# Semaphore groups written out as classes, and the hi/lo split of the next sequence's normalised activations repositioned within the Vector engine's attention slot

A Trainium2 kernel in raw Bass, reviewed for correctness before it was run.

## The reference

~~~python
import numpy as np
import jax
import jax.numpy as jnp
def _softmax(x, axis=-1):
    return jax.nn.softmax(x, axis=axis)
def _gelu(x):
    return jax.nn.gelu(x, approximate=True)
def _silu(x):
    return jax.nn.silu(x)
def _sigmoid(x):
    return jax.nn.sigmoid(x)
def _layernorm(x, axis=-1, eps=1e-05):
    m = jnp.mean(x, axis=axis, keepdims=True)
    v = jnp.var(x, axis=axis, keepdims=True)
    return (x - m) / jnp.sqrt(v + eps)
def _scatter_add(tgt, idx, src, axis=0):
    return tgt.at[idx].add(src)
def _segment_sum(src, seg, n):
    return jax.ops.segment_sum(src, seg, n)
kernel_name = 'mk_xattn_seq_d1_seqx_r4_9772ff'
def setup_inputs(seed: int=0):
    np.random.seed(seed)
    _w = jnp.asarray
    def _rec_inputs():
        import jax
        import jax.numpy as jnp
        _rk = jax.random.key(seed)
        x = 7.22e-05 + 1 * jax.random.normal(jax.random.fold_in(_rk, 1), (16, 256, 256), jnp.float32)
        _lenS = 256 - jax.random.randint(jax.random.fold_in(_rk, 7), (16,), 0, max(1, 256 // 4) + 1, jnp.int32)
        _lenS2 = 256 - jax.random.randint(jax.random.fold_in(_rk, 8), (16,), 0, max(1, 256 // 4) + 1, jnp.int32)
        _ctx_768P = jax.random.normal(jax.random.fold_in(_rk, 11), (16, 16, 192), jnp.float32)
        _ctx_768c = jax.random.dirichlet(jax.random.fold_in(_rk, 511), 0.3 * jnp.ones((16,), jnp.float32), (16, 256))
        _ctx_768t = jnp.einsum('bsk,bkd->bsd', _ctx_768c, _ctx_768P)
        _ctx_768t = _ctx_768t * jax.lax.rsqrt(jnp.mean(jnp.square(_ctx_768t)) + 1e-12) * 0.953939
        ctx_768 = -0.00055796 + 0.999787 * (_ctx_768t + 0.3 * jax.random.normal(jax.random.fold_in(_rk, 611), (16, 256, 192), jnp.float32))
        return (x, ctx_768)
    x, ctx_768 = _rec_inputs()
    def _L0_xattn_setup():
        import jax, jax.numpy as jnp
        import numpy as np
        D_MODEL = 256
        D_COND = 192
        N_HEADS = 16
        D_HEAD = 64
        D_ATTN = N_HEADS * D_HEAD
        D_FF = 4 * D_MODEL
        def _layernorm(x, g, b, eps=1e-05):
            mu = jnp.mean(x, axis=-1, keepdims=True)
            var = jnp.var(x, axis=-1, keepdims=True)
            return (x - mu) * jax.lax.rsqrt(var + eps) * g + b
        def _attention(xq, xkv, wq, wk, wv, wo, bo):
            B, S, _ = xq.shape
            T = xkv.shape[1]
            q = (xq @ wq).reshape(B, S, N_HEADS, D_HEAD)
            k = (xkv @ wk).reshape(B, T, N_HEADS, D_HEAD)
            v = (xkv @ wv).reshape(B, T, N_HEADS, D_HEAD)
            scale = D_HEAD ** (-0.5)
            attn = jnp.einsum('bihd,bjhd->bhij', q, k) * scale
            attn = jax.nn.softmax(attn, axis=-1)
            out = jnp.einsum('bhij,bjhd->bihd', attn, v).reshape(B, S, D_ATTN)
            return out @ wo + bo
        key = jax.random.key(seed)
        ks = jax.random.split(key, 16)
        B, S, T = (8, 256, 64)
        n = jax.random.normal
        inp = {'x': n(ks[0], (B, S, D_MODEL), jnp.float32), 'cond_emb': n(ks[1], (B, T, D_COND), jnp.float32), 'ln1_g': jnp.ones((D_MODEL,), jnp.float32), 'ln1_b': jnp.zeros((D_MODEL,), jnp.float32), 'ln2_g': jnp.ones((D_MODEL,), jnp.float32), 'ln2_b': jnp.zeros((D_MODEL,), jnp.float32), 'ln3_g': jnp.ones((D_MODEL,), jnp.float32), 'ln3_b': jnp.zeros((D_MODEL,), jnp.float32), 'sa_wq': n(ks[2], (D_MODEL, D_ATTN), jnp.float32) * D_MODEL ** (-0.5), 'sa_wk': n(ks[3], (D_MODEL, D_ATTN), jnp.float32) * D_MODEL ** (-0.5), 'sa_wv': n(ks[4], (D_MODEL, D_ATTN), jnp.float32) * D_MODEL ** (-0.5), 'sa_wo': n(ks[5], (D_ATTN, D_MODEL), jnp.float32) * D_ATTN ** (-0.5), 'sa_bo': jnp.zeros((D_MODEL,), jnp.float32), 'ca_wq': n(ks[6], (D_MODEL, D_ATTN), jnp.float32) * D_MODEL ** (-0.5), 'ca_wk': n(ks[7], (D_COND, D_ATTN), jnp.float32) * D_COND ** (-0.5), 'ca_wv': n(ks[8], (D_COND, D_ATTN), jnp.float32) * D_COND ** (-0.5), 'ca_wo': n(ks[9], (D_ATTN, D_MODEL), jnp.float32) * D_ATTN ** (-0.5), 'ca_bo': jnp.zeros((D_MODEL,), jnp.float32), 'ff_w1': n(ks[10], (D_MODEL, 2 * D_FF), jnp.float32) * D_MODEL ** (-0.5), 'ff_b1': jnp.zeros((2 * D_FF,), jnp.float32), 'ff_w2': n(ks[11], (D_FF, D_MODEL), jnp.float32) * D_FF ** (-0.5), 'ff_b2': jnp.zeros((D_MODEL,), jnp.float32)}
        return inp
    _L0_xattn_all = _L0_xattn_setup()
    _L0_xattn_in = {k: v for k, v in _L0_xattn_all.items() if k in ('ln1_g', 'ln1_b', 'ln2_g', 'ln2_b', 'ln3_g', 'ln3_b', 'sa_wq', 'sa_wk', 'sa_wv', 'sa_wo', 'sa_bo', 'ca_wq', 'ca_wk', 'ca_wv', 'ca_wo', 'ca_bo', 'ff_w1', 'ff_b1', 'ff_w2', 'ff_b2')}
    del _L0_xattn_all
    return {'x': x, 'ctx_768': ctx_768, 'L0_xattn_ln1_g': _L0_xattn_in['ln1_g'], 'L0_xattn_ln1_b': _L0_xattn_in['ln1_b'], 'L0_xattn_ln2_g': _L0_xattn_in['ln2_g'], 'L0_xattn_ln2_b': _L0_xattn_in['ln2_b'], 'L0_xattn_ln3_g': _L0_xattn_in['ln3_g'], 'L0_xattn_ln3_b': _L0_xattn_in['ln3_b'], 'L0_xattn_sa_wq': _L0_xattn_in['sa_wq'], 'L0_xattn_sa_wk': _L0_xattn_in['sa_wk'], 'L0_xattn_sa_wv': _L0_xattn_in['sa_wv'], 'L0_xattn_sa_wo': _L0_xattn_in['sa_wo'], 'L0_xattn_sa_bo': _L0_xattn_in['sa_bo'], 'L0_xattn_ca_wq': _L0_xattn_in['ca_wq'], 'L0_xattn_ca_wk': _L0_xattn_in['ca_wk'], 'L0_xattn_ca_wv': _L0_xattn_in['ca_wv'], 'L0_xattn_ca_wo': _L0_xattn_in['ca_wo'], 'L0_xattn_ca_bo': _L0_xattn_in['ca_bo'], 'L0_xattn_ff_w1': _L0_xattn_in['ff_w1'], 'L0_xattn_ff_b1': _L0_xattn_in['ff_b1'], 'L0_xattn_ff_w2': _L0_xattn_in['ff_w2'], 'L0_xattn_ff_b2': _L0_xattn_in['ff_b2']}
def reference(x, ctx_768, L0_xattn_ln1_g, L0_xattn_ln1_b, L0_xattn_ln2_g, L0_xattn_ln2_b, L0_xattn_ln3_g, L0_xattn_ln3_b, L0_xattn_sa_wq, L0_xattn_sa_wk, L0_xattn_sa_wv, L0_xattn_sa_wo, L0_xattn_sa_bo, L0_xattn_ca_wq, L0_xattn_ca_wk, L0_xattn_ca_wv, L0_xattn_ca_wo, L0_xattn_ca_bo, L0_xattn_ff_w1, L0_xattn_ff_b1, L0_xattn_ff_w2, L0_xattn_ff_b2):
    import jax
    import jax.numpy as jnp
    def _L0_xattn_ref(x, cond_emb, ln1_g, ln1_b, ln2_g, ln2_b, ln3_g, ln3_b, sa_wq, sa_wk, sa_wv, sa_wo, sa_bo, ca_wq, ca_wk, ca_wv, ca_wo, ca_bo, ff_w1, ff_b1, ff_w2, ff_b2):
        import jax, jax.numpy as jnp
        import numpy as np
        D_MODEL = 256
        D_COND = 192
        N_HEADS = 16
        D_HEAD = 64
        D_ATTN = N_HEADS * D_HEAD
        D_FF = 4 * D_MODEL
        def _layernorm(x, g, b, eps=1e-05):
            mu = jnp.mean(x, axis=-1, keepdims=True)
            var = jnp.var(x, axis=-1, keepdims=True)
            return (x - mu) * jax.lax.rsqrt(var + eps) * g + b
        def _attention(xq, xkv, wq, wk, wv, wo, bo):
            B, S, _ = xq.shape
            T = xkv.shape[1]
            q = (xq @ wq).reshape(B, S, N_HEADS, D_HEAD)
            k = (xkv @ wk).reshape(B, T, N_HEADS, D_HEAD)
            v = (xkv @ wv).reshape(B, T, N_HEADS, D_HEAD)
            scale = D_HEAD ** (-0.5)
            attn = jnp.einsum('bihd,bjhd->bhij', q, k) * scale
            attn = jax.nn.softmax(attn, axis=-1)
            out = jnp.einsum('bhij,bjhd->bihd', attn, v).reshape(B, S, D_ATTN)
            return out @ wo + bo
        h = _layernorm(x, ln1_g, ln1_b)
        x = _attention(h, h, sa_wq, sa_wk, sa_wv, sa_wo, sa_bo) + x
        h = _layernorm(x, ln2_g, ln2_b)
        x = _attention(h, cond_emb, ca_wq, ca_wk, ca_wv, ca_wo, ca_bo) + x
        h = _layernorm(x, ln3_g, ln3_b)
        p = h @ ff_w1 + ff_b1
        a, gate = (p[..., :D_FF], p[..., D_FF:])
        h = a * jax.nn.gelu(gate, approximate=False) @ ff_w2 + ff_b2
        return h + x
    x = _L0_xattn_ref(x, ctx_768, L0_xattn_ln1_g, L0_xattn_ln1_b, L0_xattn_ln2_g, L0_xattn_ln2_b, L0_xattn_ln3_g, L0_xattn_ln3_b, L0_xattn_sa_wq, L0_xattn_sa_wk, L0_xattn_sa_wv, L0_xattn_sa_wo, L0_xattn_sa_bo, L0_xattn_ca_wq, L0_xattn_ca_wk, L0_xattn_ca_wv, L0_xattn_ca_wo, L0_xattn_ca_bo, L0_xattn_ff_w1, L0_xattn_ff_b1, L0_xattn_ff_w2, L0_xattn_ff_b2)
    return x
_drawn_inputs = setup_inputs
def setup_inputs(seed=0):
    import zlib
    import numpy as np
    out = dict(_drawn_inputs(seed))
    spreads = {'L0_xattn_ln1_g': (1.0, 0.2),
     'L0_xattn_ln1_b': (0.0, 0.1),
     'L0_xattn_ln2_g': (1.0, 0.2),
     'L0_xattn_ln2_b': (0.0, 0.361),
     'L0_xattn_ln3_g': (1.0, 0.2),
     'L0_xattn_ln3_b': (0.0, 0.1),
     'L0_xattn_sa_bo': (0.0, 0.1),
     'L0_xattn_ca_bo': (0.0, 0.1),
     'L0_xattn_ff_b1': (0.0, 0.1),
     'L0_xattn_ff_b2': (0.0, 0.1)}
    factors = {}
    for name, (base, spread) in spreads.items():
        noise = np.random.default_rng([zlib.crc32(name.encode()), seed]).standard_normal(out[name].shape)
        drawn = base * np.exp(spread * noise) if base else spread * noise
        out[name] = jnp.asarray(drawn.astype(out[name].dtype))
    for name, factor in factors.items():
        out[name] = (out[name] * factor).astype(out[name].dtype)
    return out
~~~

## The kernel before

This version passed the check below.

~~~python
from contextlib import ExitStack
from types import SimpleNamespace
import concourse.bass as bass
from concourse import mybir
F32 = mybir.dt.float32
F32R = mybir.dt.float32r
ACT = mybir.ActivationFunctionType
ALU = mybir.AluOpType
AX = mybir.AxisListType
P = 128
B, S, D = 16, 256, 256
DC = 192
H, DH = 16, 64
DA = H * DH
FF = 4 * D
KD = D // P
TT = S // P
PAIRS = H // 2
SLOTS = B * PAIRS
UNROLL = 2 * PAIRS
XW = TT * D
SCALE = float(DH) ** -0.5
EPS = 1e-5
CH = 1024
NCH = 6
U1, T1, U2, T2 = range(4)
OWN = (slice(0, 64), slice(64, 128))
OTHER = (slice(64, 128), slice(0, 64))
MROW = (64, 0)
class Slot:
    def __init__(self, J, c, count):
        self.J, self.c, self.count = J, c, count
    def has(self, k):
        return not isinstance(self.J, int) or 0 <= k < self.count
    def wait(self, eng, sem, k, unit=1):
        if isinstance(self.J, int):
            if k > 0:
                eng.wait_ge(sem, k * unit)
        else:
            eng.wait_ge(sem, self.J * unit + k * unit)
    def x_cols(self, seq, n=1):
        if isinstance(self.J, int):
            return slice(seq * XW, (seq + n) * XW)
        return bass.ds(self.J * (XW // PAIRS) + seq * XW, n * XW)
def bounded(nc, J, last):
    return nc.s_assert_within(J, 0, last, skip_runtime_bounds_check_because="the loop's count is fixed")
def run_slots(nc, eng, first, start, last, count, body):
    loops = (count - start) // UNROLL
    while start + loops * UNROLL > count - PAIRS:
        loops -= 1
    for c in range(first, start):
        body(Slot(0, c, count))
    with eng.Fori(0, loops * UNROLL, UNROLL) as J:
        J = bounded(nc, J, (loops - 1) * UNROLL)
        for c in range(start, start + UNROLL):
            body(Slot(J, c, count))
    for c in range(start + loops * UNROLL, last):
        body(Slot(0, c, count))
def block_kernel(nc, x, ctxt, ln1_g, ln1_b, ln2_g, ln2_b, ln3_g, ln3_b, sa_wq, sa_wk, sa_wv, sa_wo,
                 sa_bo, ca_wq, ca_wk, ca_wv, ca_wo, ca_bo, ff_w1, ff_b1, ff_w2, ff_b2, out):
    ctx = ExitStack()
    with ctx:
        def sb(name, shape, dt=F32):
            return ctx.enter_context(nc.sbuf_tensor(name, shape, dt))
        def pb(name, shape):
            return ctx.enter_context(nc.psum_tensor(name, shape, F32))
        def sem(name):
            return ctx.enter_context(nc.semaphore(name))
        WA = sb("WA", [P, NCH, 2, CH], F32R)
        WB = sb("WB", [P, NCH, 2, CH], F32R)
        WOA = sb("WOA", [P, PAIRS, D])
        WOB = sb("WOB", [P, PAIRS, D])
        XR = sb("XR", [P, B * XW])
        RING = sb("RING", [P, 2, 2, 4, S], F32R)
        HT = sb("HT", [P, 2, 2, KD, S], F32R)
        CT = sb("CT", [P, 2, 3, S], F32R)
        VS = sb("VS", [P, TT, H, DH + 1])
        PT = sb("PT", [P, 2, 2 * TT * S])
        XN = sb("XN", [P, XW])
        CX = sb("CX", [P, TT, S])
        MX = sb("MX", [P, TT, P])
        ON = sb("ON", [P, 2, TT, P])
        OT = sb("OT", [P, 2, TT * P])
        STG = sb("STG", [P, CH])
        IDN = sb("IDN", [P, P])
        BOUT = sb("BOUT", [P, 3, D])
        LNG = sb("LNG", [P, 3, 2, KD])
        B1 = sb("B1", [P, 2 * FF // P])
        ST6 = sb("ST6", [P, 4, 6])
        MV = sb("MV", [P, 4, 2])
        VE = sb("VE", [P, 4])
        RSTD = sb("RSTD", [P, 4])
        MHALF = sb("MHALF", [P, 4])
        RDEN = sb("RDEN", [P, 4, 1])
        QKB = pb("QKB", [P, 512])
        VB = pb("VB", [P, 512])
        S1 = pb("S1", [P, 2, 512])
        STB = pb("STB", [P, 2, 512])
        PVB = pb("PVB", [P, 512])
        WOP = pb("WOP", [P, 512])
        d_x = [sem(f"d_x{n}") for n in range(3)]
        d_sm = sem("d_sm")
        d_wA = [sem(f"d_wA{n}") for n in range(3)]
        d_wst = sem("d_wst")
        d_wo = sem("d_wo")
        d_wo2 = sem("d_wo2")
        d_cx = sem("d_cx")
        d_out = sem("d_out")
        s_whi = sem("s_whi")
        s_wlo = sem("s_wlo")
        s_ph = sem("s_ph")
        s_pw = sem("s_pw")
        s_id0 = sem("s_id0")
        s_id = sem("s_id")
        s_ini = sem("s_ini")
        s_rz = sem("s_rz")
        s_ring = sem("s_ring")
        def stages(tag):
            return SimpleNamespace(**{n: sem(f"{n}{tag}") for n in
                                      ("pe_qk", "pe_v", "pe_s1", "pe_st", "pe_pv", "pe_mt", "pe_ot", "pe_wo",
                          "pe_ht", "pe_ct", "act_hi", "act_dup", "act_exp", "act_mt", "act_ot",
                          "act_hf", "act_ch", "dve_lo", "dve_max", "dve_rc", "dve_on", "dve_v",
                          "dve_st", "dve_mv", "dve_xn", "dve_hh", "dve_ht", "dve_cl", "dve_xo",
                          "pl_ve", "pl_rs", "pl_xb")})
        class Phase:
            def __init__(self, n, W, WO, d_wo):
                self.n, self.W, self.WO, self.d_wo = n, W, WO, d_wo
                self.cross = n == 1
                self.sem = stages(f"_{n}")
            def h_passes(self, w, par):
                for k in range(KD):
                    for wp, ap in ((0, 0), (0, 1), (1, 0)):
                        yield self.W[:, w + k, wp, :], HT[:, par, ap, k, :]
            def kv_passes(self, w, par):
                if not self.cross:
                    yield from self.h_passes(w, par)
                    return
                for chunk, wp, tile in ((w, 0, 0), (w, 0, 2), (w, 1, 0), (w + 1, 0, 1), (w + 1, 1, 1)):
                    yield self.W[:, chunk, wp, :], CT[:, par, tile, :]
        ph1 = Phase(0, WA, WOA, d_wo)
        ph2 = Phase(1, WB, WOB, d_wo2)
        def sequence_of(c):
            return c // PAIRS, c % PAIRS, (c // PAIRS) % 2
        def pe_transpose_h(e, sl, a, seq):
            sl.wait(e, a.dve_xn, PAIRS * (seq + 1))
            for k in range(KD):
                for t in range(TT):
                    last = e.transpose(VB[:, k * S + t * P:k * S + (t + 1) * P],
                                       XN[:, t * D + k * P:t * D + (k + 1) * P], IDN[:, :])
            last.then_inc(a.pe_ht, PAIRS)
        def pe_transpose_ctx(e, sl, a, seq):
            sl.wait(e, d_cx, PAIRS * (seq + 1), 4)
            for k in range(2):
                for t in range(TT):
                    last = e.transpose(VB[:, k * S + t * P:k * S + (t + 1) * P],
                                       CX[:, t, k * P:(k + 1) * P], IDN[:, :])
            last.then_inc(a.pe_ct, PAIRS)
        def pe_slot(e, ph, sl):
            a, c = ph.sem, sl.c
            seq, pair, _ = sequence_of(c)
            if sl.has(c + 1):
                nseq, npair, npar = sequence_of(c + 1)
                if npair == 0:
                    sl.wait(e, a.dve_ht, PAIRS * (nseq + 1))
                    if ph.cross:
                        sl.wait(e, a.dve_cl, PAIRS * (nseq + 1))
                sl.wait(e, a.dve_lo, c + 1)
                for m, passes in enumerate((list(ph.h_passes(0, npar)), list(ph.kv_passes(2, npar)))):
                    for n, (w, act) in enumerate(passes):
                        last = e.matmul(QKB[:, m * S:(m + 1) * S], w[:, npair * P:(npair + 1) * P], act,
                                        start=n == 0, stop=n == len(passes) - 1)
                last.then_inc(a.pe_qk, 1)
            if sl.has(c):
                sl.wait(e, a.act_mt, c + 1)
                sl.wait(e, a.dve_lo, c + 1)
                sl.wait(e, a.act_dup, c + 1)
                sl.wait(e, a.act_exp, c)
                r = c % 2
                for i in range(2):
                    for kt in range(TT):
                        o = STB[:, i, kt * S:(kt + 1) * S]
                        e.matmul(o, RING[:, r, i, T1, kt * P:(kt + 1) * P], RING[:, r, i, U1, :],
                                 start=True, stop=False)
                        last = e.matmul(o, RING[:, r, i, T2, kt * P:(kt + 1) * P], RING[:, r, i, U2, :],
                                        start=False, stop=True)
                last.then_inc(a.pe_st, 1)
            def weighted_v(i):
                s = c - 1
                if i == 0:
                    sl.wait(e, a.act_exp, s + 1)
                    sl.wait(e, a.dve_v, s + 2 - s % 2)
                    sl.wait(e, a.dve_on, s)
                for qt in range(TT):
                    o = PVB[:, (qt * 2 + i) * (DH + 1):(qt * 2 + i + 1) * (DH + 1)]
                    for kt in range(TT):
                        q0 = i * 512 + kt * S + qt * P
                        last = e.matmul(o, PT[:, s % 2, q0:q0 + P], VS[:, kt, (s % PAIRS) * 2 + i, :],
                                        start=kt == 0, stop=kt == TT - 1)
                if i == 1:
                    last.then_inc(a.pe_pv, 1)
            if sl.has(c - 1):
                weighted_v(0)
            if pair % 2 == 0 and c >= 0 and sl.has(c):
                par = seq % 2
                sl.wait(e, a.dve_v, c)
                sl.wait(e, a.act_hf, PAIRS * (seq + (2 if pair == 6 and sl.has(c + 8) else 1)))
                if ph.cross:
                    sl.wait(e, a.dve_cl, PAIRS * (seq + (2 if pair >= 4 and sl.has(c + 8) else 1)))
                for t in range(TT):
                    passes = list(ph.kv_passes(4, par))
                    for n, (w, act) in enumerate(passes):
                        last = e.matmul(VB[:, t * S:(t + 1) * S], act[:, t * P:(t + 1) * P],
                                        w[:, pair * P:pair * P + 4 * DH],
                                        start=n == 0, stop=n == len(passes) - 1)
                last.then_inc(a.pe_v, 2)
            if ph.cross and pair == 3 and c >= 0 and sl.has(c + PAIRS):
                sl.wait(e, a.dve_v, c + 1)
                pe_transpose_ctx(e, sl, a, seq + 1)
            if pair == 5 and c >= 0 and sl.has(c + PAIRS):
                sl.wait(e, a.dve_v, c + 1)
                pe_transpose_h(e, sl, a, seq + 1)
            if sl.has(c + 1):
                sl.wait(e, a.act_hi, c + 2)
                sl.wait(e, a.act_mt, c + 1)
                sl.wait(e, a.act_ot, c - 2)
                r = (c + 1) % 2
                for i in range(2):
                    for qt in range(TT):
                        last = e.matmul(S1[:, 1 - i, qt * S:(qt + 1) * S],
                                        RING[OWN[i], r, i, U1, qt * P:(qt + 1) * P],
                                        RING[OWN[i], r, i, T1, :], start=True, stop=True)
                last.then_inc(a.pe_s1, 1)
            if sl.has(c - 1):
                weighted_v(1)
            if sl.has(c - 3):
                s = c - 3
                p = s % PAIRS
                sl.wait(e, a.act_ot, s + 1)
                if p == 0:
                    sl.wait(e, a.dve_xo, s)
                for t in range(TT):
                    last = e.matmul(WOP[:, t * D:(t + 1) * D], OT[:, s % 2, t * P:(t + 1) * P],
                                    ph.WO[:, p, :], start=p == 0 and t == 0, stop=p == PAIRS - 1,
                                    skip_group_check=True)
                last.then_inc(a.pe_wo, 1)
            if sl.has(c - 2):
                s = c - 2
                if sl.has(c + 1):
                    sl.wait(e, a.dve_max, c + 2)
                sl.wait(e, a.dve_on, s + 1)
                for t in range(TT):
                    last = e.transpose(S1[:, 1, t * P:(t + 1) * P], ON[:, s % 2, t, :], IDN[:, :])
                last.then_inc(a.pe_ot, 1)
            if sl.has(c + 1):
                sl.wait(e, a.dve_max, c + 2)
                for t in range(TT):
                    last = e.transpose(S1[:, 0, t * P:(t + 1) * P], MX[:, t, :], IDN[:, :])
                last.then_inc(a.pe_mt, 1)
        def act_gain_bias(e, sl, a, n, seq):
            sl.wait(e, a.pe_ht, PAIRS * (seq + 1))
            for k in range(KD):
                last = e.activation(XN[:, k * S:(k + 1) * S], VB[:, k * S:(k + 1) * S], ACT.Identity,
                                    bias=LNG[:, n, 1, k:k + 1], scale=LNG[:, n, 0, k:k + 1])
            last.then_inc(a.act_hf, PAIRS)
        def act_ctx(e, sl, a, seq):
            sl.wait(e, a.pe_ct, PAIRS * (seq + 1))
            sl.wait(e, a.pe_v, PAIRS * (seq - 1))
            e.activation(CT[:, seq % 2, 0:2, :], VB[:, :].rearrange("p (a s) -> p a s", a=2),
                         ACT.Copy).then_inc(a.act_ch, PAIRS)
        def act_slot(e, ph, sl):
            a, c = ph.sem, sl.c
            seq, pair, _ = sequence_of(c)
            r = (c + 1) % 2
            if sl.has(c + 1):
                sl.wait(e, a.pe_qk, c + 2)
                sl.wait(e, a.pe_st, c)
                for i in range(2):
                    last = e.activation(RING[OWN[i], r, i, U1:T1 + 1, :],
                                        QKB[OWN[i], :].rearrange("p (a s) -> p a s", a=2), ACT.Copy)
                last.then_inc(a.act_hi, 1)
            if sl.has(c):
                sl.wait(e, a.pe_st, c + 1)
                sl.wait(e, a.pe_pv, c - 1)
                e.activation(PT[:, c % 2, :], STB[:, :, :].rearrange("p i n -> p (i n)"), ACT.Exp,
                             scale=SCALE).then_inc(a.act_exp, 1)
            if sl.has(c + 1):
                sl.wait(e, a.act_hi, c + 2)
                for i in range(2):
                    e.activation(RING[OTHER[i], r, i, U1, :], RING[OWN[i], r, i, U1, :].bitcast(F32), ACT.Copy)
                    last = e.activation(RING[OWN[i], r, i, T2, :], RING[OWN[i], r, i, T1, :].bitcast(F32), ACT.Copy)
                last.then_inc(a.act_dup, 1)
            if ph.cross and pair == 3 and c >= 0 and sl.has(c + PAIRS):
                act_ctx(e, sl, a, seq + 1)
            if pair == 5 and c >= 0 and sl.has(c + PAIRS):
                act_gain_bias(e, sl, a, ph.n, seq + 1)
            if sl.has(c - 2):
                s = c - 2
                sl.wait(e, a.pe_ot, s + 1)
                sl.wait(e, a.pe_wo, s - 1)
                e.activation(OT[:, s % 2, :], S1[:, 1, 0:TT * P], ACT.Copy).then_inc(a.act_ot, 1)
            if sl.has(c + 1):
                sl.wait(e, a.pe_mt, c + 2)
                for i in range(2):
                    m = slice(MROW[i], MROW[i] + 1)
                    last = e.activation(RING[m, r, i, U2, :], S1[m, 0, 0:S], ACT.Copy)
                last.then_inc(a.act_mt, 1)
        def x_tile(sl, seq, t):
            if isinstance(sl.J, int):
                return slice(seq * XW + t * D, seq * XW + (t + 1) * D)
            return bass.ds(sl.J * (sl.per * XW // PAIRS) + seq * XW + t * D, D)
        def dve_stats(e, sl, a, seq, per=1, tiles=TT):
            for t in range(tiles):
                last = e.bn_stats(ST6[:, t, :], XR[:, x_tile(sl, per * seq, t)])
            last.then_inc(a.dve_st, PAIRS)
        def dve_await_stats(e, sl, a, seq):
            sl.wait(e, a.dve_st, PAIRS * (seq + 1))
        def dve_aggregate(e, sl, a, seq, tiles=TT):
            for t in range(tiles):
                last = e.bn_aggr(MV[:, t, :], ST6[:, t, :])
            last.then_inc(a.dve_mv, PAIRS)
        def dve_normalize(e, sl, a, seq, per=1, tiles=TT, dest=None):
            sl.wait(e, a.pl_rs, PAIRS * (seq + 1))
            dest = XN if dest is None else dest
            for t in range(tiles):
                last = e.tensor_scalar(dest[:, t * D:(t + 1) * D], XR[:, x_tile(sl, per * seq, t)],
                                       MV[:, t, 0:1], RSTD[:, t:t + 1], ALU.subtract, ALU.mult)
            last.then_inc(a.dve_xn, PAIRS)
        def dve_split_h(e, sl, a, seq):
            sl.wait(e, a.act_hf, PAIRS * (seq + 1))
            sl.wait(e, a.pe_v, PAIRS * (seq - 1))
            sl.wait(e, a.pe_qk, PAIRS * (seq - 1))
            h = XN[:, :].rearrange("p (k s) -> p k s", k=KD)
            e.tensor_copy(HT[:, seq % 2, 0, :, :], h).then_inc(a.dve_hh, PAIRS)
            sl.wait(e, a.dve_hh, PAIRS * (seq + 1))
            e.tensor_tensor(HT[:, seq % 2, 1, :, :], h, HT[:, seq % 2, 0, :, :].bitcast(F32),
                            ALU.subtract).then_inc(a.dve_ht, PAIRS)
        def dve_ctx(e, sl, a, seq):
            sl.wait(e, a.act_ch, PAIRS * (seq + 1))
            ct = seq % 2
            e.tensor_tensor(CT[:, ct, 2, :], VB[:, 0:S], CT[:, ct, 0, :].bitcast(F32), ALU.subtract)
            e.tensor_tensor(CT[64:128, ct, 1, :], VB[64:128, S:2 * S], CT[64:128, ct, 1, :].bitcast(F32),
                            ALU.subtract).then_inc(a.dve_cl, PAIRS)
        def dve_slot(e, ph, sl):
            a, c = ph.sem, sl.c
            seq, pair, _ = sequence_of(c)
            r = (c + 1) % 2
            if pair == 2 and c >= 0 and sl.has(PAIRS * (seq + 1)):
                dve_await_stats(e, sl, a, seq + 1)
            if sl.has(c + 1):
                sl.wait(e, a.act_hi, c + 2)
                for i in range(2):
                    e.tensor_tensor(RING[OWN[i], r, i, U2, :], QKB[OWN[i], 0:S],
                                    RING[OWN[i], r, i, U1, :].bitcast(F32), ALU.subtract)
                    last = e.tensor_tensor(RING[OTHER[i], r, i, T1, :], QKB[OWN[i], S:2 * S],
                                           RING[OWN[i], r, i, T1, :].bitcast(F32), ALU.subtract)
                last.then_inc(a.dve_lo, 1)
            if pair % 2 == 0 and c >= 0 and sl.has(c):
                sl.wait(e, a.pe_v, c + 2)
                sl.wait(e, a.pe_pv, c - 6)
                e.tensor_copy(VS[:, :, 2 * pair:2 * pair + 4, 0:DH],
                              VB[:, :].rearrange("p (t h d) -> p t h d", t=TT, h=4)).then_inc(a.dve_v, 2)
            if ph.cross and pair == 3 and c >= 0 and sl.has(c + PAIRS):
                dve_ctx(e, sl, a, seq + 1)
            if sl.has(c + 1):
                sl.wait(e, a.pe_s1, c + 2)
                sl.wait(e, a.pe_mt, c + 1)
                e.tensor_reduce(MX[:, :, 0:P:64].rearrange("p t i -> p i t"),
                                S1[:, :, :].rearrange("p i (t s) -> p i t s", t=TT),
                                AX.X, ALU.max, negate=True).then_inc(a.dve_max, 1)
            if sl.has(c - 1):
                s = c - 1
                pv = PVB[:, 0:4 * (DH + 1)].rearrange("p (g d) -> p g d", d=DH + 1)
                sl.wait(e, a.pe_pv, s + 1)
                e.reciprocal(RDEN[:, :, :], pv[:, :, DH:DH + 1]).then_inc(a.dve_rc, 1)
                sl.wait(e, a.dve_rc, s + 1)
                sl.wait(e, a.pe_ot, s - 1)
                e.tensor_tensor(ON[:, s % 2, :, :].rearrange("p t (i d) -> p (t i) d", i=2), pv[:, :, 0:DH],
                                RDEN[:, :, :].to_broadcast([P, 4, DH]), ALU.mult).then_inc(a.dve_on, 1)
            if c >= 0 and sl.has(PAIRS * (seq + 1)):
                if pair == 1:
                    dve_stats(e, sl, a, seq + 1)
                if pair == 2:
                    dve_aggregate(e, sl, a, seq + 1)
                if pair == 3:
                    dve_normalize(e, sl, a, seq + 1)
                if pair == 6:
                    dve_split_h(e, sl, a, seq + 1)
            if pair == 2 and c > PAIRS:
                sl.wait(e, a.pe_wo, PAIRS * seq)
                sl.wait(e, a.pl_xb, PAIRS * seq)
                cols = sl.x_cols(seq - 1)
                e.tensor_tensor(XR[:, cols], WOP[:, :], XR[:, cols], ALU.add).then_inc(a.dve_xo, PAIRS)
        def pool_rstd(e, sl, a, seq, tiles=TT):
            sl.wait(e, a.dve_mv, PAIRS * (seq + 1))
            e.tensor_scalar(VE[:, 0:tiles], MV[:, 0:tiles, 1], EPS, None, ALU.add).then_inc(a.pl_ve, PAIRS)
            sl.wait(e, a.pl_ve, PAIRS * (seq + 1))
            e.tensor_tensor(RSTD[:, 0:tiles], VE[:, 0:tiles], MHALF[:, 0:tiles], ALU.pow) \
                .then_inc(a.pl_rs, PAIRS)
        def pool_add_bias(e, sl, a, n, seq, per=1):
            sl.wait(e, a.dve_xn, PAIRS * (seq + 1))
            for t in range(TT * per):
                xt = XR[:, x_tile(sl, per * seq, t)]
                last = e.tensor_tensor(xt, xt, BOUT[:, n, :], ALU.add)
            last.then_inc(a.pl_xb, PAIRS)
        def pool_phase(e, a, n, W, base, count, per=1):
            def step(sl, seq):
                pool_rstd(e, sl, a, seq, TT * per)
                pool_add_bias(e, sl, a, n, seq, per)
            zero = Slot(0, 0, SLOTS)
            zero.per = per
            step(zero, 0)
            first = 1
            if W is not None:
                Wf = W[:, :, :, :].rearrange("p n a c -> p (n a c)")
                with e.Fori(0, NCH * PAIRS, PAIRS) as J:
                    J = bounded(nc, J, (NCH - 1) * PAIRS)
                    sl = Slot(J, 0, SLOTS)
                    sl.per = per
                    step(sl, 1)
                    off = J * (2 * CH // PAIRS)
                    e.wait_ge(d_wst, J * (32 // PAIRS) + 32 * base + 32)
                    e.tensor_copy(Wf[:, bass.ds(off, CH)], STG[:, :]).then_inc(s_ph, PAIRS)
                    e.wait_ge(s_ph, J + PAIRS * base + PAIRS)
                    e.tensor_tensor(Wf[:, bass.ds(off + CH, CH)], STG[:, :],
                                    Wf[:, bass.ds(off, CH)].bitcast(F32), ALU.subtract).then_inc(s_pw, 1)
                first += NCH
            with e.Fori(0, (count - first) * PAIRS, PAIRS) as J:
                J = bounded(nc, J, (count - first - 1) * PAIRS)
                sl = Slot(J, 0, SLOTS)
                sl.per = per
                step(sl, first)
        NCK = B // 2
        FU = NCK * PAIRS
        CW = 2 * S
        fs = SimpleNamespace(**{n: sem(f"{n}_f") for n in
                                ("pe_f1", "pe_f2", "pe_ht", "act_g", "act_hf", "dve_hf", "dve_hh", "dve_hl",
                          "dve_st", "dve_mv", "dve_xn", "dve_ch", "dve_ht", "dve_xo",
                          "pl_ve", "pl_rs", "pl_xb")})
        FHT = RING[:, :, :, :, :].rearrange("p r i u s -> p (r i u s)") \
            .rearrange("p (r a k s) -> p r a k s", r=2, a=2, k=KD)
        FH = HT[:, :, :, :, :].rearrange("p r a k s -> p (r a k s)") \
            .rearrange("p (r a s) -> p r a s", r=2, a=2)
        FG = PT[:, 0, :].rearrange("p (r s) -> p r s", r=2)
        FV = PT[:, 1, :].rearrange("p (r s) -> p r s", r=2)
        FXN = VS[:, :, :, :].rearrange("p t h d -> p (t h d)")[:, 0:2 * XW]
        AG = (S1, STB)
        TB = (PVB, WOP)
        OB = (QKB, VB)
        def w1(k, part, col):
            return WA[:, 2 * k + col // CH, part, col % CH:col % CH + P]
        def w2(f, part):
            return WA[:, 4 + f // 4, part, (f % 4) * D:(f % 4 + 1) * D]
        def pe_ffn_h(e, sl, chunk):
            sl.wait(e, fs.dve_xn, PAIRS * (chunk + 1))
            sl.wait(e, fs.act_hf, PAIRS * chunk)
            for k in range(KD):
                for t in range(2 * TT):
                    last = e.transpose(TB[k][:, t * P:(t + 1) * P], FXN[:, t * D + k * P:t * D + (k + 1) * P],
                                       IDN[:, :])
            last.then_inc(fs.pe_ht, PAIRS)
        def pe_ffn(e, sl):
            c = sl.c
            chunk, f = c // PAIRS, c % PAIRS
            if sl.has(c):
                if f == 0:
                    sl.wait(e, fs.dve_ht, PAIRS * (chunk + 1))
                sl.wait(e, fs.dve_hf, c - 1)
                for g in range(2):
                    n = 0
                    for k in range(KD):
                        for wp, ap in ((0, 0), (0, 1), (1, 0)):
                            last = e.matmul(AG[c % 2][:, g, :], w1(k, wp, g * FF + f * P),
                                            FHT[:, chunk % 2, ap, k, :], start=n == 0, stop=n == 5)
                            n += 1
                last.then_inc(fs.pe_f1, 1)
            if sl.has(c - 1):
                s = c - 1
                f = s % PAIRS
                sl.wait(e, fs.dve_hl, s + 1)
                if f == 0:
                    sl.wait(e, fs.dve_xo, s)
                for t in range(2 * TT):
                    for n, (hp, wp) in enumerate(((0, 0), (0, 1), (1, 0))):
                        last = e.matmul(OB[t // 2][:, (t % 2) * D:(t % 2 + 1) * D],
                                        FH[:, s % 2, hp, t * P:(t + 1) * P], w2(f, wp),
                                        start=f == 0 and n == 0 and t % 2 == 0,
                                        stop=f == PAIRS - 1 and n == 2, skip_group_check=True)
                last.then_inc(fs.pe_f2, 1)
            if c >= 0 and c % PAIRS == 5 and sl.has(c + PAIRS):
                pe_ffn_h(e, sl, chunk + 1)
        def act_ffn_h(e, sl, chunk):
            sl.wait(e, fs.pe_ht, PAIRS * (chunk + 1))
            for k in range(KD):
                last = e.activation(FXN[:, k * CW:(k + 1) * CW], TB[k][:, :], ACT.Identity,
                                    bias=LNG[:, 2, 1, k:k + 1], scale=LNG[:, 2, 0, k:k + 1])
            last.then_inc(fs.act_hf, PAIRS)
        def act_ffn(e, sl):
            c = sl.c
            if sl.has(c):
                f = c % PAIRS
                sl.wait(e, fs.pe_f1, c + 1)
                sl.wait(e, fs.dve_hf, c - 1)
                e.activation(FG[:, c % 2, :], AG[c % 2][:, 1, :], ACT.Gelu,
                             bias=B1[:, PAIRS + f:PAIRS + f + 1]).then_inc(fs.act_g, 1)
            if c >= 0 and c % PAIRS == 5 and sl.has(c + PAIRS):
                act_ffn_h(e, sl, c // PAIRS + 1)
        def dve_ffn_split(e, sl, chunk):
            sl.wait(e, fs.act_hf, PAIRS * (chunk + 1))
            sl.wait(e, fs.pe_f1, PAIRS * (chunk - 1))
            h = FXN.rearrange("p (k s) -> p k s", k=KD)
            e.tensor_copy(FHT[:, chunk % 2, 0, :, :], h).then_inc(fs.dve_ch, PAIRS)
            sl.wait(e, fs.dve_ch, PAIRS * (chunk + 1))
            e.tensor_tensor(FHT[:, chunk % 2, 1, :, :], h, FHT[:, chunk % 2, 0, :, :].bitcast(F32),
                            ALU.subtract).then_inc(fs.dve_ht, PAIRS)
        def dve_ffn(e, sl):
            c = sl.c
            chunk, f = c // PAIRS, c % PAIRS
            if f == 2 and chunk + 1 < NCK + (0 if isinstance(sl.J, int) else 99):
                dve_await_stats(e, sl, fs, chunk + 1)
            if sl.has(c):
                r = c % 2
                sl.wait(e, fs.act_g, c + 1)
                e.scalar_tensor_tensor(FV[:, r, :], AG[r][:, 0, :], B1[:, f:f + 1], FG[:, r, :],
                                       ALU.add, ALU.mult).then_inc(fs.dve_hf, 1)
                sl.wait(e, fs.dve_hf, c + 1)
                sl.wait(e, fs.pe_f2, c - 1)
                e.tensor_copy(FH[:, r, 0, :], FV[:, r, :]).then_inc(fs.dve_hh, 1)
                sl.wait(e, fs.dve_hh, c + 1)
                e.tensor_tensor(FH[:, r, 1, :], FV[:, r, :], FH[:, r, 0, :].bitcast(F32),
                                ALU.subtract).then_inc(fs.dve_hl, 1)
            if f == 0 and c > 0:
                sl.wait(e, fs.pe_f2, c)
                sl.wait(e, fs.pl_xb, c)
                for h in range(2):
                    if isinstance(sl.J, int):
                        cols = slice((2 * (chunk - 1) + h) * XW, (2 * (chunk - 1) + h + 1) * XW)
                    else:
                        cols = bass.ds(sl.J * (2 * XW // PAIRS) + (2 * (chunk - 1) + h) * XW, XW)
                    last = e.tensor_tensor(XR[:, cols], OB[h][:, :], XR[:, cols], ALU.add)
                last.then_inc(fs.dve_xo, PAIRS)
            if sl.has(PAIRS * (chunk + 1)) and chunk + 1 < NCK + (0 if isinstance(sl.J, int) else 99):
                if f == 1:
                    dve_stats(e, sl, fs, chunk + 1, 2, 2 * TT)
                if f == 2:
                    dve_aggregate(e, sl, fs, chunk + 1, 2 * TT)
                if f == 3:
                    dve_normalize(e, sl, fs, chunk + 1, 2, 2 * TT, FXN)
                if f == 6:
                    dve_ffn_split(e, sl, chunk + 1)
        def with_per(body, per):
            def inner(sl):
                sl.per = per
                body(sl)
            return inner
        def attention(eng, slot, ph):
            run_slots(nc, eng, -1, PAIRS - 1, SLOTS + 3, SLOTS, with_per(lambda sl: slot(eng, ph, sl), 1))
        def ffn(eng, slot):
            run_slots(nc, eng, 0, PAIRS - 1, FU + 1, FU, with_per(lambda sl: slot(eng, sl), 2))
        def first(per=1):
            sl = Slot(0, 0, SLOTS)
            sl.per = per
            return sl
        block = ctx.enter_context(nc.Block())
        STAGES1 = (STG[:, :], PT[:, 0, :], PT[:, 1, :])
        RAW1 = [w[k * P:(k + 1) * P, :] for w in (sa_wq, sa_wk, sa_wv) for k in range(KD)]
        @block.sync
        def _(e):
            xv = x.rearrange("b (t p) d -> p b t d", p=P)
            XV = XR[:, :].rearrange("p (b t d) -> p b t d", b=B, t=TT)
            e.dma_start(XV[:, 0, :, :], xv[:, 0, :, :]).then_inc(d_x[0], 16)
            for n in range(NCH):
                if n >= 3:
                    e.wait_ge(s_wlo, n - 2)
                e.dma_start(STAGES1[n % 3], RAW1[n]).then_inc(d_wA[n % 3], 16)
            for b in range(1, 4):
                e.dma_start(XV[:, b, :, :], xv[:, b, :, :]).then_inc(d_x[1], 16)
            e.dma_start(WOA[:, :, :], sa_wo.rearrange("(g p) n -> p g n", p=P)).then_inc(d_wo, 16)
            for b in range(4, B):
                e.dma_start(XV[:, b, :, :], xv[:, b, :, :]).then_inc(d_x[2], 16)
            e.dma_start(WOB[:, :, :], ca_wo.rearrange("(g p) n -> p g n", p=P)).then_inc(d_wo2, 16)
            e.wait_ge(s_wlo, NCH)
            for n in range(NCH):
                if n:
                    e.wait_ge(s_pw, n)
                half = STG.shape[0] // 2
                if n < 2:
                    src = ca_wq[n * P:(n + 1) * P, :]
                elif n % 2 == 0:
                    src = (ca_wk if n == 2 else ca_wv)[0:P, :]
                else:
                    rest = (ca_wk if n == 3 else ca_wv)[P:DC, :]
                if n < 2 or n % 2 == 0:
                    e.dma_start(STG[0:half, :], src[0:half, :]).then_inc(d_wst, 16)
                    e.dma_start(STG[half:P, :], src[half:P, :]).then_inc(d_wst, 16)
                else:
                    e.dma_start(STG[0:half, :], rest).then_inc(d_wst, 16)
                    e.dma_start(STG[half:P, :], rest).then_inc(d_wst, 16)
            cv = ctxt.rearrange("b (t p) d -> b p t d", p=P)
            def load_ctx(sl, seq):
                sl.wait(e, ph2.sem.pe_ct, PAIRS * seq)
                if isinstance(sl.J, int):
                    src = cv[seq, :, :, :]
                else:
                    src = ctxt.rearrange("b (t p) d -> (b t) p d", p=P)[bass.ds(sl.J * (TT // 2) // 4 + seq * TT, TT), :, :] \
                        .rearrange("t p d -> p t d")
                e.dma_start(CX[:, :, 0:DC], src).then_inc(d_cx, 16)
                e.dma_start(CX[:, :, DC:S], src[:, :, P:DC]).then_inc(d_cx, 16)
            load_ctx(Slot(0, 0, SLOTS), 0)
            e.wait_ge(s_pw, NCH)
            w1v = ff_w1.rearrange("(k p) (c n) -> k c p n", p=P, n=CH)
            w2v = ff_w2.rearrange("(h g p) n -> h p g n", g=4, p=P)
            for n in range(NCH):
                if n:
                    e.wait_ge(s_pw, NCH + n)
                if n < 4:
                    src, dst = w1v[n // 2, n % 2, :, :], STG[:, :]
                else:
                    src, dst = w2v[n - 4, :, :, :], STG[:, :].rearrange("p (g n) -> p g n", g=4)
                half = P // 2
                e.dma_start(dst[0:half], src[0:half]).then_inc(d_wst, 16)
                e.dma_start(dst[half:P], src[half:P]).then_inc(d_wst, 16)
                load_ctx(Slot(0, 0, SLOTS), n + 1)
            for seq in range(NCH + 1, B):
                load_ctx(Slot(0, 0, SLOTS), seq)
            ov = out.rearrange("b (t p) d -> b p t d", p=P)
            for chunk in range(NCK):
                e.wait_ge(fs.dve_xo, PAIRS * (chunk + 1))
                for b in (2 * chunk, 2 * chunk + 1):
                    e.dma_start(ov[b, :, :, :], XV[:, b, :, :]).then_inc(d_out, 16)
            e.wait_ge(d_out, 16 * B)
        @block.gpsimd
        def _(e):
            e.memset(IDN[:, :], 0.0).then_inc(s_id0, 1)
            e.memset(MHALF[:, :], -0.5).then_inc(s_ini, 1)
            e.wait_ge(s_id0, 1)
            e.affine_select(out=IDN[:, :], in_=IDN[:, :], compare_op=ALU.not_equal, fill=1.0, base=0,
                            pattern=[[-1, P]], channel_multiplier=1).then_inc(s_id, 1)
            e.memset(MX[:, :, :], 0.0).then_inc(s_ini, 1)
            e.memset(VS[:, :, :, :], 1.0).then_inc(s_ini, 1)
            e.wait_ge(s_ini, 3)
            e.wait_ge(d_sm, 16 * 10)
            pool_phase(e, ph1.sem, 0, WB, 0, B)
            e.wait_ge(ph1.sem.dve_xo, SLOTS)
            e.wait_ge(ph1.sem.pe_wo, SLOTS)
            pool_phase(e, ph2.sem, 1, WA, NCH, B)
            e.wait_ge(ph2.sem.dve_xo, SLOTS)
            pool_phase(e, fs, 2, None, 0, NCK, per=2)
        @block.scalar
        def _(e):
            for n, v in enumerate((sa_bo, ca_bo, ff_b2)):
                e.dma_start(BOUT[:, n, :], v.partition_broadcast(P)).then_inc(d_sm, 16)
            for n, (g, b) in enumerate(((ln1_g, ln1_b), (ln2_g, ln2_b), (ln3_g, ln3_b))):
                for m, v in enumerate((g, b)):
                    e.dma_start(LNG[:, n, m, :], v.rearrange("(k p) -> p k", p=P),
                                allow_slow_non_contiguous=True).then_inc(d_sm, 16)
            e.dma_start(B1[:, :], ff_b1.rearrange("(k p) -> p k", p=P),
                        allow_slow_non_contiguous=True).then_inc(d_sm, 16)
            for n in range(NCH):
                e.wait_ge(d_wA[n % 3], 16 * (n // 3 + 1))
                e.activation(WA[:, n, 0, :], STAGES1[n % 3], ACT.Copy).then_inc(s_whi, 1)
            e.wait_ge(d_sm, 16 * 10)
            act_gain_bias(e, first(), ph1.sem, 0, 0)
            attention(e, act_slot, ph1)
            act_ctx(e, first(), ph2.sem, 0)
            act_gain_bias(e, first(), ph2.sem, 1, 0)
            attention(e, act_slot, ph2)
            act_ffn_h(e, first(2), 0)
            ffn(e, act_ffn)
        @block.vector
        def _(e):
            for r in range(2):
                for i in range(2):
                    e.memset(RING[OTHER[i], r, i, U2:T2 + 1, :].bitcast(F32), 0.0).then_inc(s_rz, 1)
            e.wait_ge(s_rz, 4)
            for r in range(2):
                for i in range(2):
                    e.memset(RING[MROW[i]:MROW[i] + 1, r, i, T2, :].bitcast(F32), 1.0).then_inc(s_ring, 1)
            sl, a = first(), ph1.sem
            e.wait_ge(d_x[0], 16)
            dve_stats(e, sl, a, 0)
            dve_await_stats(e, sl, a, 0)
            dve_aggregate(e, sl, a, 0)
            e.wait_ge(s_ini, 3)
            dve_normalize(e, sl, a, 0)
            for n in range(NCH):
                e.wait_ge(s_whi, n + 1)
                e.tensor_tensor(WA[:, n, 1, :], STAGES1[n % 3], WA[:, n, 0, :].bitcast(F32),
                                ALU.subtract).then_inc(s_wlo, 1)
            dve_split_h(e, sl, a, 0)
            e.wait_ge(d_x[1], 48)
            e.wait_ge(d_x[2], 16 * (B - 4))
            attention(e, dve_slot, ph1)
            a = ph2.sem
            e.wait_ge(ph1.sem.dve_xo, SLOTS)
            dve_stats(e, sl, a, 0)
            dve_await_stats(e, sl, a, 0)
            dve_aggregate(e, sl, a, 0)
            dve_normalize(e, sl, a, 0)
            dve_ctx(e, sl, a, 0)
            dve_split_h(e, sl, a, 0)
            attention(e, dve_slot, ph2)
            e.wait_ge(ph2.sem.dve_xo, SLOTS)
            sl = first(2)
            dve_stats(e, sl, fs, 0, 2, 2 * TT)
            dve_await_stats(e, sl, fs, 0)
            dve_aggregate(e, sl, fs, 0, 2 * TT)
            dve_normalize(e, sl, fs, 0, 2, 2 * TT, FXN)
            dve_ffn_split(e, sl, 0)
            ffn(e, dve_ffn)
        @block.tensor
        def _(e):
            e.wait_ge(s_id, 1)
            pe_transpose_h(e, first(), ph1.sem, 0)
            e.wait_ge(s_wlo, NCH)
            e.wait_ge(s_ring, 4)
            e.wait_ge(d_wo, 16)
            attention(e, pe_slot, ph1)
            e.wait_ge(ph1.sem.dve_v, SLOTS)
            pe_transpose_ctx(e, first(), ph2.sem, 0)
            e.wait_ge(ph2.sem.dve_cl, PAIRS)
            pe_transpose_h(e, first(), ph2.sem, 0)
            e.wait_ge(s_pw, NCH)
            e.wait_ge(d_wo2, 16)
            e.wait_ge(ph1.sem.dve_xo, SLOTS)
            attention(e, pe_slot, ph2)
            e.wait_ge(ph2.sem.dve_xo, SLOTS)
            pe_ffn_h(e, first(2), 0)
            e.wait_ge(s_pw, 2 * NCH)
            ffn(e, pe_ffn)
_INS = ['x', 'ctx_768', 'L0_xattn_ln1_g', 'L0_xattn_ln1_b', 'L0_xattn_ln2_g', 'L0_xattn_ln2_b',
        'L0_xattn_ln3_g', 'L0_xattn_ln3_b', 'L0_xattn_sa_wq', 'L0_xattn_sa_wk', 'L0_xattn_sa_wv',
        'L0_xattn_sa_wo', 'L0_xattn_sa_bo', 'L0_xattn_ca_wq', 'L0_xattn_ca_wk', 'L0_xattn_ca_wv',
        'L0_xattn_ca_wo', 'L0_xattn_ca_bo', 'L0_xattn_ff_w1', 'L0_xattn_ff_b1', 'L0_xattn_ff_w2',
        'L0_xattn_ff_b2']
def kernel(**inputs):
    import numpy as _np
    import concourse.bacc as _bacc
    from concourse import mybir as _mybir
    from concourse.bass_utils import run_bass_kernel_spmd as _run
    nc = _bacc.Bacc("TRN2", target_bir_lowering=False, num_devices=1)
    arrays, args = {}, []
    for name in _INS:
        a = _np.ascontiguousarray(inputs[name])
        arrays[f"in_{name}_dram"] = a
        args.append(nc.dram_tensor(f"in_{name}_dram", a.shape, _mybir.dt.from_np(a.dtype),
                                   kind="ExternalInput").ap())
    args.append(nc.dram_tensor("out_dram", (B, S, D), F32, kind="ExternalOutput").ap())
    block_kernel(nc, *args)
    r = _run(nc, [arrays], core_ids=[0])
    return r.results[0]["out_dram"]
~~~

## The change

The change replaces the two `SimpleNamespace` semaphore groups with explicit classes, `Stages` for the two attention phases and `FfnStages` for the feed-forward phase, keeping every semaphore name. It also issues `dve_split_h` for the next sequence at the start of the Vector slot with `pair == 6`, ahead of that slot's query/key residuals, V copy, row maximum and output scaling. The high and low halves in `HT` are then ready earlier for TensorE, which first needs them in the following slot, when it projects pair 0 of the next sequence.

~~~diff
--- before.py
+++ after.py
@@ -1,6 +1,5 @@
 from contextlib import ExitStack
-from types import SimpleNamespace
 import concourse.bass as bass
 from concourse import mybir
 F32 = mybir.dt.float32
 F32R = mybir.dt.float32r
@@ -114,20 +113,47 @@
         s_id = sem("s_id")
         s_ini = sem("s_ini")
         s_rz = sem("s_rz")
         s_ring = sem("s_ring")
-        def stages(tag):
-            return SimpleNamespace(**{n: sem(f"{n}{tag}") for n in
-                                      ("pe_qk", "pe_v", "pe_s1", "pe_st", "pe_pv", "pe_mt", "pe_ot", "pe_wo",
-                          "pe_ht", "pe_ct", "act_hi", "act_dup", "act_exp", "act_mt", "act_ot",
-                          "act_hf", "act_ch", "dve_lo", "dve_max", "dve_rc", "dve_on", "dve_v",
-                          "dve_st", "dve_mv", "dve_xn", "dve_hh", "dve_ht", "dve_cl", "dve_xo",
-                          "pl_ve", "pl_rs", "pl_xb")})
+        class Stages:
+            def __init__(self, tag):
+                self.pe_qk = sem("pe_qk" + tag)
+                self.pe_v = sem("pe_v" + tag)
+                self.pe_s1 = sem("pe_s1" + tag)
+                self.pe_st = sem("pe_st" + tag)
+                self.pe_pv = sem("pe_pv" + tag)
+                self.pe_mt = sem("pe_mt" + tag)
+                self.pe_ot = sem("pe_ot" + tag)
+                self.pe_wo = sem("pe_wo" + tag)
+                self.pe_ht = sem("pe_ht" + tag)
+                self.pe_ct = sem("pe_ct" + tag)
+                self.act_hi = sem("act_hi" + tag)
+                self.act_dup = sem("act_dup" + tag)
+                self.act_exp = sem("act_exp" + tag)
+                self.act_mt = sem("act_mt" + tag)
+                self.act_ot = sem("act_ot" + tag)
+                self.act_hf = sem("act_hf" + tag)
+                self.act_ch = sem("act_ch" + tag)
+                self.dve_lo = sem("dve_lo" + tag)
+                self.dve_max = sem("dve_max" + tag)
+                self.dve_rc = sem("dve_rc" + tag)
+                self.dve_on = sem("dve_on" + tag)
+                self.dve_v = sem("dve_v" + tag)
+                self.dve_st = sem("dve_st" + tag)
+                self.dve_mv = sem("dve_mv" + tag)
+                self.dve_xn = sem("dve_xn" + tag)
+                self.dve_hh = sem("dve_hh" + tag)
+                self.dve_ht = sem("dve_ht" + tag)
+                self.dve_cl = sem("dve_cl" + tag)
+                self.dve_xo = sem("dve_xo" + tag)
+                self.pl_ve = sem("pl_ve" + tag)
+                self.pl_rs = sem("pl_rs" + tag)
+                self.pl_xb = sem("pl_xb" + tag)
         class Phase:
             def __init__(self, n, W, WO, d_wo):
                 self.n, self.W, self.WO, self.d_wo = n, W, WO, d_wo
                 self.cross = n == 1
-                self.sem = stages(f"_{n}")
+                self.sem = Stages(f"_{n}")
             def h_passes(self, w, par):
                 for k in range(KD):
                     for wp, ap in ((0, 0), (0, 1), (1, 0)):
                         yield self.W[:, w + k, wp, :], HT[:, par, ap, k, :]
@@ -345,8 +371,10 @@
             seq, pair, _ = sequence_of(c)
             r = (c + 1) % 2
             if pair == 2 and c >= 0 and sl.has(PAIRS * (seq + 1)):
                 dve_await_stats(e, sl, a, seq + 1)
+            if pair == 6 and sl.has(PAIRS * (seq + 1)):
+                dve_split_h(e, sl, a, seq + 1)
             if sl.has(c + 1):
                 sl.wait(e, a.act_hi, c + 2)
                 for i in range(2):
                     e.tensor_tensor(RING[OWN[i], r, i, U2, :], QKB[OWN[i], 0:S],
@@ -382,10 +410,8 @@
                 if pair == 2:
                     dve_aggregate(e, sl, a, seq + 1)
                 if pair == 3:
                     dve_normalize(e, sl, a, seq + 1)
-                if pair == 6:
-                    dve_split_h(e, sl, a, seq + 1)
             if pair == 2 and c > PAIRS:
                 sl.wait(e, a.pe_wo, PAIRS * seq)
                 sl.wait(e, a.pl_xb, PAIRS * seq)
                 cols = sl.x_cols(seq - 1)
@@ -431,12 +457,28 @@
                 step(sl, first)
         NCK = B // 2
         FU = NCK * PAIRS
         CW = 2 * S
-        fs = SimpleNamespace(**{n: sem(f"{n}_f") for n in
-                                ("pe_f1", "pe_f2", "pe_ht", "act_g", "act_hf", "dve_hf", "dve_hh", "dve_hl",
-                          "dve_st", "dve_mv", "dve_xn", "dve_ch", "dve_ht", "dve_xo",
-                          "pl_ve", "pl_rs", "pl_xb")})
+        class FfnStages:
+            def __init__(self):
+                self.pe_f1 = sem("pe_f1_f")
+                self.pe_f2 = sem("pe_f2_f")
+                self.pe_ht = sem("pe_ht_f")
+                self.act_g = sem("act_g_f")
+                self.act_hf = sem("act_hf_f")
+                self.dve_hf = sem("dve_hf_f")
+                self.dve_hh = sem("dve_hh_f")
+                self.dve_hl = sem("dve_hl_f")
+                self.dve_st = sem("dve_st_f")
+                self.dve_mv = sem("dve_mv_f")
+                self.dve_xn = sem("dve_xn_f")
+                self.dve_ch = sem("dve_ch_f")
+                self.dve_ht = sem("dve_ht_f")
+                self.dve_xo = sem("dve_xo_f")
+                self.pl_ve = sem("pl_ve_f")
+                self.pl_rs = sem("pl_rs_f")
+                self.pl_xb = sem("pl_xb_f")
+        fs = FfnStages()
         FHT = RING[:, :, :, :, :].rearrange("p r i u s -> p (r i u s)") \
             .rearrange("p (r a k s) -> p r a k s", r=2, a=2, k=KD)
         FH = HT[:, :, :, :, :].rearrange("p r a k s -> p (r a k s)") \
             .rearrange("p (r a s) -> p r a s", r=2, a=2)
~~~

## The check

The check is the build for the chip, then a run in the instruction-level simulator with its race detector on. The run must end, and the outputs must be finite and agree with the reference within bounds. The ways it can end:

A. it passes
B. a data race: two accesses to the same memory (SBUF, PSUM or DRAM) that nothing orders, a PSUM bank conflict among them
C. a semaphore race: a wait that different increments can meet, or an increment or clear that is not ordered with a wait and can change what the wait sees
D. deadlock or hang: instructions wait on each other for ever, whether the build finds the cycle, the simulator stops, or the run times out
E. NaN or inf turns up in an output or on the way
F. wrong values: finite, but they differ from the reference by more than the check allows
G. a read of memory that was never written or still holds another tile's data, or an access out of bounds
H. the build refuses the kernel: no space, an operand or instruction that the hardware rules do not allow, or a check of the builder such as low-precision accumulation
I. the chip stops the program with an error

## The review, before the run

**Deadlock from the earlier wait (highest risk).** Let C be a slot with pair 6. The Vector engine now stops at the top of slot C on `sl.wait(e, a.act_hf, PAIRS * (seq + 1))`, called with `seq + 1`.
- That count comes from `act_gain_bias` in ACT slot C-1 (pair 5). It waits on `pe_ht` from TensorE slot C-1.
- Before its transposes, TensorE slot C-1 needs `dve_lo` C, `dve_on` C-2, `dve_v` C and `dve_xn`. Vector slot C-2 leaves `dve_lo` = C, `dve_on` = C-2 and `dve_v` = C. `dve_xn` comes from pair 3.
- ACT slot C-1 before the gain needs `pe_qk` C+1 and `pe_st` C, both from TensorE slot C-1. The latter needs `act_mt` C, from ACT slot C-2.
- Nothing on this path needs Vector slot C. The moved wait closes no cycle.

**Guard and trips.** The new condition drops `c >= 0`.
- The only negative slot is c = -1, and `-1 % 8` is 7, so pair 6 cannot match.
- `run_slots` gives loops = 121 // 16 = 7: static slots -1..6, looped slots 7..118, static slots 119..130.
- Splits occur at 6, 14, ..., 118, for sequences 1 to 15. At 126, `sl.has(128)` is false.
- With the prologue split of sequence 0, `dve_ht` reaches 128. Each split still happens once per phase.

**HT reuse.** The split writes `HT[:, (seq+1) % 2]`, last read for sequence seq-1.
- Its waits moved with it: `pe_v` and `pe_qk` at `PAIRS * seq`.
- V adds 2 per even pair and QK adds 1 per slot, so 8·seq means every reader of sequence seq-1 has finished.
- J advances by 16, so parity is constant across trips.

**Ordering lost through `dve_ht` (the place deserving least trust).** Previously `dve_ht` followed all the other Vector work of slot C. TensorE's wait on it in slot C+1 therefore covered that work indirectly, and it no longer does. Each conflict needs another wait that covers it:
- QKB rewrite and RING reads: `sl.wait(e, a.dve_lo, c + 1)` requires C+2, the residuals of slot C.
- PVB rewrite: `sl.wait(e, a.dve_on, s)` with s = C, after both reads of PVB in slot C.
- VS reads: `dve_v` at `s + 2 - s % 2` = C+2, the pair 6 copy.
- S1 rewrite: TensorE already waited for `dve_max` C+2 inside slot C, before its MX transpose.
- ON and MX reads: `dve_on` s+1 and `dve_max` c+2, both explicit.

These waits already served the pairs that have no `dve_ht` wait. Nothing leaned on the old position.

**XN.** `dve_normalize` writes it at pair 3, TensorE reads it, and ACT overwrites it after `pe_ht`. The split reads it after `act_hf`. The next writer is the following sequence's normalise, later in the same Vector stream and behind Vector's own wait for `dve_rc` in slot C.

**VB.** ACT's read ends before TensorE's pair 6 V matmul, which waits for `act_hf` at seq+2. The Vector copy waits for `pe_v` c+2. The split itself touches no PSUM.

**Same-engine read after write.** The `dve_hh` increment and wait still stand between the rounded copy and the subtraction. The Trainium skill's VectorE page says that program order alone does not make such a read safe, and this pair does not rely on it.

**Semaphore classes.** `Stages` has all 32 former names in the same order, and `FfnStages` has all 17. The tags produce the same strings. Every `SimpleNamespace` use is gone along with its import, and `sem` resolves as an enclosing function. Semaphore counts and SBUF and PSUM allocations do not change.

**Pool and DMA chains.** Among others, they depend on `dve_mv`, `dve_xn`, `pe_ct` and `s_pw`, and at the phase ends on `dve_xo` and `pe_wo`. None of these depends on where in slot 6 the split stands.

**Numerics and operands.** The two split instructions keep their shapes, dtypes, partitions and arithmetic. No result changes and no new read of unwritten memory appears.

Chances: A 95%, B 2%, C 0.5%, D 1.5%, E 0.2%, F 0.4%, G 0.2%, H 0.2%, I 0%.

Forecast: A.

## The result

The version passed the check.

## Why

The version passed. Only one edit changes the instruction streams: `dve_split_h` moves from near the end of the Vector slot with pair 6, called C here, to before the query/key residuals. `Stages` lists the same 32 names as before and `FfnStages` the same 17, with the same tags.

**The earlier wait closes no cycle.** The split stops first on `sl.wait(e, a.act_hf, PAIRS * (seq + 1))`, called with `seq + 1`.
- In code order the holder is `act_gain_bias` in ACT slot C-1, which waits for `pe_ht` from TensorE slot C-1.
- Before those transposes TensorE needs `dve_lo` C, `dve_v` C and `dve_on` C-2. All three come from Vector slot C-2. It also needs `dve_xn`, from the normalise at pair 3.
- It needs `act_mt` C, `act_dup` C and `act_exp` C-1 as well. ACT slot C-2 gives all three.
- In slot C-1 Vector has already waited for `pe_s1` C+1, which TensorE issues after `pe_ht`. The transposes are therefore done before Vector reaches slot C.

A split at the top of the pair 4 slot, C-2, would hang (not run). Vector would wait for `act_hf`, which needs `pe_ht`, which needs `dve_lo` C on TensorE, whose increment would stand behind the split.

**The ordering that `dve_ht` no longer carries is not needed.** In slot C+1 TensorE waits for `sl.wait(e, a.dve_ht, PAIRS * (nseq + 1))`. That used to follow the rest of Vector slot C. Each conflict has its own wait:
- QKB and RING: `sl.wait(e, a.dve_lo, c + 1)` asks for C+2, reached by the residuals of slot C.
- PVB: `sl.wait(e, a.dve_on, s)` with s = C, reached when the scaling for C-1 ends in slot C.
- VS: `sl.wait(e, a.dve_v, s + 2 - s % 2)` asks for C+2, the pair 6 copy.
- S1: TensorE met `dve_max` C+2 in slot C, before the MX transpose.

If the `dve_on` wait before the PVB rewrite had been left out for slots that wait on `dve_ht`, the old place would have covered it through Vector's program order. The new place would not, and PVB could be overwritten while the scaling reads it (not run). The residuals and the V copy are also covered by `dve_max` C+2, which Vector signals after both and TensorE meets in slot C.

**HT and XN.** The split writes the `HT` half last read for sequence seq-1. Its waits for `pe_v` and `pe_qk` at 8·seq moved with it, and those counts mean that every such read has ended. The split reads `XN` after `act_hf`. The next writer of `XN` is a later normalise, of the next sequence or the next phase, on the same engine and behind Vector's own wait for `dve_rc` in slot C.

**Trip counts.** The new guard lacks `c >= 0`. The only negative slot is -1, and `-1 % 8` is 7. With 7 loop trips, the static slots are -1 to 6 and 119 to 130, and the looped ones are 7 to 118. Splits fall at 6, 14, ..., 118, and `sl.has(128)` is false at 126. With the prologue split there are 16 per phase. The same guard with pair 7 would have run at slot -1, where `seq + 1` is 0 and `sl.has(0)` is true. It would have split sequence 0 twice and put `dve_ht` 8 ahead for the whole phase (not run).

**What stays open.** Both versions passed, and no run leaves a single wait out. Nothing shown tells whether the earlier split saves time.

## On a chip

The pass does not measure whether stopping Vector earlier on `act_hf` gains or loses time on a chip; nothing shown bears on that. The VectorE skill page describes a hang that needs an instruction with two SBUF tensor inputs starting in different quadrants. By the code, the split's subtraction reads `XN` and `HT` both from partition 0, and its new neighbours, the residuals, take one input from PSUM, so the move sets up no such pair.

## The review in hindsight

The forecast was right. The step that decided it was asking what the old position had covered by accident: "TensorE's wait on it in slot C+1 therefore covered that work indirectly, and it no longer does." The review then found a separate wait, with its number, for each of QKB, PVB, VS and S1.

The second deciding step was following `act_hf` back to Vector slot C-2 and seeing that "Nothing on this path needs Vector slot C."

That trace is slightly incomplete. It leaves out TensorE's waits for `act_exp` C-1 and `act_dup` C in slot C-1, and ACT's wait for `pe_pv` C-2 before its exponential. The first two come from ACT slot C-2 and the third from TensorE slot C-2, so the conclusion stands. The shorter proof was not used: Vector's own wait for `pe_s1` C+1 in slot C-1 already implies that `pe_ht` was issued.

## What to carry to other kernels

When an instruction that signals a semaphore moves earlier in its engine's stream, list all the work it used to follow. For each buffer in that list, find another wait with a high enough count on the engine that waited for it. When a wait moves earlier, trace its increment back and check that nothing on the way needs work now standing behind the wait. When a guard loses a term such as `c >= 0`, evaluate it at every prologue and epilogue slot.
